# A change to a kernel

A Trainium2 kernel in raw Bass. Each change is traced through the code before it is run; then its result is given, and at the end why.

## The inputs

From the reference program:

~~~python
kernel_name = 'mk_gps_d1_gnn_r8_49f28c'
~~~

The reference program's inputs, by name, type and shape:

~~~text
x: float32 [1250, 512]
src: int32 [40000]
dst: int32 [40000]
L0_gnn_W1: float32 [512, 1024]
L0_gnn_att_src1: float32 [8, 128]
L0_gnn_att_dst1: float32 [8, 128]
L0_gnn_b1: float32 [1024]
L0_gnn_W2: float32 [1024, 512]
L0_gnn_att_src2: float32 [8, 64]
L0_gnn_att_dst2: float32 [8, 64]
L0_gnn_b2: float32 [512]
L0_mix_w_qkv: float32 [512, 1536]
L0_mix_ln_gamma: float32 [512]
L0_mix_ln_beta: float32 [512]
L0_mix_w_out: float32 [512, 512]
L0_mix_b_out: float32 [512]
L0_ffn_router_w: float32 [64, 512]
L0_ffn_w1: float32 [256, 512]
L0_ffn_b1: float32 [256]
L0_ffn_w2: float32 [512, 256]
L0_ffn_b2: float32 [512]
~~~

## The kernel

This version passes the check below. Parts that the changes do not touch are left out, as marked.

~~~python
from contextlib import ExitStack
import concourse.bass as bass
from concourse import mybir
F32 = mybir.dt.float32
BF16 = mybir.dt.bfloat16
I32 = mybir.dt.int32
I16 = mybir.dt.int16
U16 = mybir.dt.uint16
U32 = mybir.dt.uint32
ALU = mybir.AluOpType
ACT = mybir.ActivationFunctionType
AX = mybir.AxisListType.X
R = 125
BANK = 512
# ... lines 15 to 20 left out
class Semaphores:
    def __init__(self, nc):
        self.nc, self.held, self.old = nc, [], []
    def new(self, name):
# ... lines 25 to 29 left out
        for sem in sems:
# ... lines 31 to 41 left out
        self.N, self.D = x.shape
        self.T = self.N // R
        self.E = src.shape[0]
        self.ET = self.E // R
        self.H, self.C1 = att.shape
        self.C2 = att2.shape[1]
# ... lines 48 to 56 left out
class Chain:
    def __init__(self, engine, sem, base=0):
        self.engine, self.sem, self.base, self.n = engine, sem, base, 0
    def at(self, base):
        self.base, self.n = base, 0
    def __call__(self, instruction):
        self.n += 1
        instruction.then_inc(self.sem, 1)
        self.engine.wait_ge(self.sem, self.base + self.n)
# ... lines 66 to 76 left out
class Counting:
    G, BASE = 2, 16
    W = 28
    BEFORE = 13
    NB = 10
    TOFF = 2048
    def __init__(self, s, ctx, nc):
# ... lines 84 to 88 left out
        def sb(name, shape, dt=F32):
            return ctx.enter_context(nc.sbuf_tensor(name, shape, dt))
# ... lines 91 to 121 left out
def project(nc, s, cnt, src, dst, x, w1, wqkv, att_src1, att_dst1, w2, att_src2, att_dst2, arena, arena2, WQKV, QK, V, CT, ident,
            identb, adcol, w2att, h1_dram, rows_dram):
    T, KC, H, D, C1, C2, HC, N, ET = s.T, s.KC, s.H, s.D, s.C1, s.C2, s.HC, s.N, s.ET
    G, DIG, BASE, W, NB = cnt.G, cnt.DIG, cnt.BASE, cnt.W, cnt.NB
# ... lines 126 to 136 left out
    with ExitStack() as ctx:
        def sb(name, shape, dt=F32):
            return ctx.enter_context(nc.sbuf_tensor(name, shape, dt))
        def ps(name, shape, dt=F32):
            return ctx.enter_context(nc.psum_tensor(name, shape, dt))
        def sem(name):
            return s.sems.new(name)
        xs = [sb(f"x_in{i}", [R, D]) for i in range(2)]
        xn = [sb(f"xn{i}", [R, D]) for i in range(2)]
        pieces = []
        def part(of, at, p, n):
# ... lines 148 to 163 left out
        rows = part(arena2, 7 * HC2, 2 * H, N)
        att1, watt = sb("att1_T", [128, 2 * H]), sb("w1_att", [128, KC, 2 * H])
        stat, mv = sb("ln_stat", [R, 2, 6]), sb("ln_mean_var", [R, 2, 2])
        rstd, var_eps, scratch = (sb(f"ln_{n}", [R, 2]) for n in ("rstd", "var_eps", "scratch"))
# ... lines 168 to 185 left out
        xn_ready, xT_done, xT_out, qk_done, qk_out, h1_done, h1_out, v_done, v_out = (sem(n) for n in (
# ... lines 187 to 261 left out
        def _(dve):
# ... lines 263 to 274 left out
            def normalise(u):
                if u:
                    dve.wait_ge(root_done, u)
                else:
                    root_guess(dve, link, rstd[:, :], var_eps[:, :], mv[:, :, 1])
                    newton(dve, link, rstd[:, :], var_eps[:, :], scratch[:, :])
                for i in range(2):
                    if u:
                        dve.wait_ge(xT_done, 2 * u - 1 + i)
                    dve.tensor_scalar(xn[i][:, :], xs[i][:, :], mv[:, i, 0:1], rstd[:, i:i + 1], ALU.subtract, ALU.mult)\
                       .then_inc(xn_ready, 1)
                dve.wait_ge(xn_ready, 2 * u + 2)
# ... lines 287 to 384 left out
        def _(act):
# ... lines 386 to 393 left out
            def keep_xT(t):
                u, i = divmod(t, 2)
                act.wait_ge(xT_done, t + 1)
                if u >= 2:
                    act.wait_ge(row_done, u - 1)
                act.activation(xT[u % 2][:, :, i * R:(i + 1) * R], (p_v if t == 1 else p_xT)[:, 0:KC * R].rearrange("p (k r) -> p k r", k=KC),
                               ACT.Copy).then_inc(xT_out, 1)
# ... lines 401 to 422 left out
            def keep_counts(a):
                act.wait_ge(unpacked_ready, a + 1)
                act.activation(CT[:, :, a * P2:(a + 1) * P2], unpacked.rearrange("p g j c -> p (g j) c"), ACT.Copy,
                               accum_out=cnt.found[:, a:a + 1]).then_inc(counts_out, 1)
# ... lines 427 to 461 left out
        def _(pe):
            def turn(t):
                pe.wait_ge(xn_ready, t + 1)
                if t > 1:
                    pe.wait_ge(xT_out, t)
                to = p_v if t == 1 else p_xT
                for k in range(KC):
                    last = pe.transpose(to[:, k * R:(k + 1) * R], xn[t % 2][:, k * 128:(k + 1) * 128], ident[0:R, 0:R])
                last.then_inc(xT_done, 1)
# ... lines 471 to 586 left out
def general_path(nc, s, cnt, CT):
    T, ET, N = s.T, s.ET, s.N
    COLS = [(k * 4 * R, min(4 * R, (T - 4 * k) * R)) for k in range(3)]
    flag = cnt.wrong_i[0:1, 0:1]
    with ExitStack() as ctx:
        def sb(name, shape, dt=F32):
            return ctx.enter_context(nc.sbuf_tensor(name, shape, dt))
        sem = s.sems.new
# ... lines 595 to 600 left out
        onehot, used, done, out, key_ready, begun, iotas, pool_chain = (sem(f"general_{n}") for n in (
# ... lines 602 to 657 left out
def attend(nc, s, x, gamma, beta, w_out, b_out, QK, V, CT, weights, arena, ident, identb, rows_dram, mask_dram, oT_dram, wc_dram,
           x_bias_dram, h1_dram, pair0, peaks, adcol, as8, as2, shift_dram, shift_rows, rstd, var_eps, scratch, last_heads, opened):
    T, KC, H, D, N = s.T, s.KC, s.H, s.D, s.N
    M = 2 * D // 128
    C = D // H
    PAIRS = H // 2
# ... lines 664 to 669 left out
    RING = 4
    HALF = T // 2
# ... lines 672 to 679 left out
    with ExitStack() as ctx:
        def sb(name, shape, dt=F32):
            return ctx.enter_context(nc.sbuf_tensor(name, shape, dt))
        def ps(name, shape, dt=F32):
            return ctx.enter_context(nc.psum_tensor(name, shape, dt))
        sem = s.sems.new
# ... lines 686 to 688 left out
        bias = weights[0:R, at_w:at_w + D]
# ... lines 690 to 693 left out
        last = L[:, H:H + 2, :].rearrange("p a n -> p (a n)").bitcast(BF16)
        cb = last[:, 0:N].rearrange("p (t r) -> p t r", t=T)
        mk = [last[:, N:2 * N], last[:, 2 * N:3 * N]]
        junk = [last[:, 3 * N:4 * N], sb("see_1_junk", [R, N], BF16)[:, :]]
        gcol, bcol = sb("mix_gamma", [128, KC]), sb("mix_beta", [128, KC])
        mean_m, one_row = sb("mix_mean", [128, 128]), sb("one_row", [1, R])
        at = [sb(f"relu_scores{i}", [R, 2, 2, P2]) for i in range(RING)]
        oT = [sb(f"mix_heads_T{i}", [128, PAIRS, P2]) for i in range(2)]
        bcolb = oT[1][:, :, 0:R]
        stat, mv = sb("mix_stat", [R, 6]), sb("mix_mv", [R, 2])
# ... lines 704 to 706 left out
        rows, tiny, minus_big = shift_rows[1][0:2 * H, 0, :], *(small[:, i:i + 1] for i in range(2))
        p_s = [ps(f"p_scores{i}", [R, BANK]) for i in range(4)]
        p_o = [ps(f"p_heads{i}", [128, BANK]) for i in range(2)]
# ... lines 710 to 721 left out
        see_done, seen, tiny_ready, logs_ready, cols_ready, shift_rows_done, shift_rows_out, shift_stored, shift_chain = (sem(n) for n in (
# ... lines 723 to 807 left out
        def _(act):
# ... lines 809 to 817 left out
            def mask_part(t, half):
# ... lines 819 to 824 left out
                act.activation(mk[t % 2][:, half * HALF * R:(half + 1) * HALF * R].rearrange("p (t r) -> p t r", r=R),
                               p_mb[:, 0:HALF * RS].rearrange("p (t r) -> p t r", r=RS)[:, :, 0:R], ACT.Identity, scale=BIG,
                               bias=minus_big[:, 0:1]).then_inc(mask_ready if half else mask_half, 1)
# ... lines 828 to 850 left out
            for j in opened.WEIGHTS:
                act.wait_ge(first_added[j], 1)
                act.activation(QK[j][0:R, :], QK[j][0:R, :], ACT.Exp, bias=as2[:, j, 0:1]).then_inc(first_weights, 1)
            act.wait_ge(first_weights, len(opened.WEIGHTS))
        @block.vector
        def _(dve):
            mix, count = Chain(dve, mix_chain), Chain(dve, count_chain)
# ... lines 858 to 862 left out
            def keep_bias():
                dve.wait_ge(bias_done, 1)
                dve.tensor_copy(bias, p_y[0:R, :]).then_inc(bias_out, 1)
            def stats(t):
                dve.wait_ge(back_done, t + 1)
                mix(dve.bn_stats(stat[:, :], p_y[0:R, :]))
                dve.sem_inc(stats_read, 1)
                mix(dve.bn_aggr(mv[:, :], stat[:, :]))
                root_guess(dve, mix, rstd[:, t:t + 1], var_eps[:, t:t + 1], mv[:, 1:2])
                dve.sem_inc(guess_ready, 1)
            def self_loops(t):
                own = CT[:, t, t * R:(t + 1) * R]
# ... lines 875 to 879 left out
            def see(t, h):
# ... lines 881 to 887 left out
                dve.sem_inc(turns, 1)
                dve.tensor_tensor_reduce(out=junk[n % 2], in0=a_src[:, h, :], in1=mk[t % 2], scale=1.0, scalar=-3.0e38, op0=ALU.add,
                                         op1=ALU.max, accum_out=peaks[:, t, h:h + 1]).then_inc(see_done, 1)
            def shift_columns():
# ... lines 892 to 897 left out
                dve.sem_inc(cols_ready, 1)
                dve.tensor_scalar(as8[0:R, :, :], a, 1.0 - SLOPE, None, ALU.mult)
                link(dve.tensor_scalar(as2[:, :, :], a, SLOPE, None, ALU.mult))
            def shift_part(k):
                t0, t1 = SHIFTS[k]
                dve.wait_ge(shift_rows_done, k + 1)
                dve.tensor_copy(rows[:, t0 * R:t1 * R], p_m[0:2 * H, 0:(t1 - t0) * R]).then_inc(shift_rows_out, 1)
            def scale_log(t):
                dve.wait_ge(logs_ready, t + 1)
                count(dve.scalar_tensor_tensor(L[:, t, :], L[:, t, :], BIG, L[:, t, :], ALU.mult, ALU.min))
                dve.sem_inc(logs_scaled, 1)
# ... lines 909 to 913 left out
            def first_log_counts(j):
                dve.wait_ge(first_made[j], 1)
                dve.tensor_tensor(QK[j][0:R, :], QK[j][0:R, :], L[:, j, :], ALU.add).then_inc(first_added[j], 1)
# ... lines 917 to 950 left out
            dve.sem_inc(seen, 1)
# ... lines 952 to 957 left out
            dve.tensor_copy(oT[(STEPS - 1) % 2][:, PAIRS - 1, :], p_o[q % 2][:, 0:P2]).then_inc(o_out, 1)
            dve.wait_ge(o_out, q + 1)
        @block.tensor
        def _(pe):
# ... lines 962 to 994 left out
            def heads_back(t):
                step, i = divmod(t, 2)
                pe.wait_ge(o_out, PAIRS * (step + 1))
# ... lines 998 to 1050 left out
def gat_sums(nc, s, layer, C, haug, result_of, as8, as2, shift_dram, logs, p, rows, first=None, ffn=None):
    T, N, H = s.T, s.N, s.H
    PAIRS = H // 2
    W = C + 1
    BOTH = 2 * W <= BANK // 3
    OW = 2 * W if BOTH else W
    PB = BANK // OW
    NB = -(-T // PB)
# ... lines 1059 to 1063 left out
    with ExitStack() as ctx:
        def sb(name, shape, dt=F32):
            return ctx.enter_context(nc.sbuf_tensor(f"{name}_{layer}", shape, dt))
        def sem(name):
            return s.sems.new(f"{name}_{layer}")
        total, inv = sb("total", [R, T]), sb("inv_total", [R, T])
        p_o = [[ctx.enter_context(nc.psum_tensor(f"p_sums{i}{b}_{layer}", [128, BANK], F32)) for b in range(NB)] for i in range(2)]
# ... lines 1071 to 1073 left out
        exponents_ready, logits, weights, used, inv_ready, sums_out, evac_chain = (sem(n) for n in (
            "exponents_ready", "logits_ready", "weights_ready", "weights_used", "inv_total_ready", "sums_out",
            "evac_chain"))
        s.sems.begin_at(T, used)
        s.sems.begin_at(2 * T, sums_out)
# ... lines 1079 to 1084 left out
            EARLY = opened.BY_DMA
        else:
            READY, EARLY = 0, ()
# ... lines 1088 to 1093 stand in the diff
        s.sems.clear_old()
        block = ctx.enter_context(nc.Block())
        @block.sync
        def _(sp):
            def load(h, i):
                sp.dma_start(rows[i].rearrange("p q n -> p (q n)"), shift_dram[ds(h, 1), :].to_broadcast([128, 2 * N]))\
                  .then_inc(rows_loaded[i], 16)
            if first:
                by_rows(sp, h1_loaded, haug[:, 1, :, :].rearrange("p t w -> p (t w)"), h1_dram[1].rearrange("r t w -> r (t w)"))
                for u in range(1, PAIRS):
                    sp.wait_ge(exponents_ready, (2 * u - 1) * T)
                    load(2 * u, 0)
                    if u + 1 < PAIRS:
                        sp.wait_ge(h1_loaded, 32 * u)
                        if u + 2 == PAIRS:
# ... lines 1109 to 1115 left out
            else:
# ... lines 1117 to 1127 left out
                sp.dma_start(f.gnn_bias[:, :], gnn_bias[None, :].to_broadcast([R, s.D])).then_inc(last_loaded, 16)
                sp.dma_start(f.b2b[:, :], ffn_b2[None, :].to_broadcast([R, s.D])).then_inc(last_loaded, 16)
                with nc.allow_non_contiguous_dma(reason="one short vector, once"):
                    sp.dma_start(f.b1c[:, :], ffn_b1.rearrange("(f p) -> p f", p=128)).then_inc(last_loaded, 16)
                sp.wait_ge(last_loaded, 32 * T + 48)
        @block.vector
        def _(dve):
            link = Chain(dve, evac_chain)
            LINKS = NB
            def exponents(u, i, j, made=1):
# ... lines 1138 to 1141 left out
                dve.scalar_tensor_tensor(p[j], rows[i][:, 0, :], as8[:, j, ds(h, 1)], rows[i][:, 1, :], ALU.add, ALU.max)\
                   .then_inc(exponents_ready, made)
            def plus_log_count(h, j):
                dve.wait_ge(exponents_ready, h * T + j + 1)
                dve.tensor_tensor(p[j][0:R, :], p[j][0:R, :], logs[0:R, j, :], ALU.add).then_inc(logits, 1)
            def inverse_totals(h, i):
                link.at(h * LINKS)
                own = i * W if BOTH else 0
                dve.wait_ge(used, (h + 2) * T)
                dve.wait_ge(sums_out, (h + 2) * T)
                for b, (d0, d1) in enumerate(banks):
                    sums = p_o[i][b][0:R, 0:(d1 - d0) * OW].rearrange("p (d w) -> p d w", w=OW)[:, :, own:own + W]
# ... lines 1154 to 1159 stand in the diff
                    for j in range(T):
                        if first and i == 0 and READY and j + LA in opened.MADE:
                            pass
# ... lines 1163 to 1170 left out
            if READY:
                dve.sem_inc(exponents_ready, READY)
                dve.sem_inc(logits, len(opened.ADDED))
            for j in range(READY, LA):
                exponents(0, 0, j, 1 + (READY > 0 and j + 1 in opened.MADE))
            pair(0, first=True)
# ... lines 1177 to 1183 stand in the diff
                for i in range(2):
                    for j in BY_DMA:
                        if first and i == 0 and j in EARLY:
                            continue
                        pool.wait_ge(exponents_ready, (2 * u + i) * T + j + 1)
                        pool.sem_inc(turns, 1)
                        pool.dma_start(p[j], logs[:, j, :], accum_op=ALU.add).then_inc(added[j], 16)
            if READY:
                pair(0, first=True)
            with pool.Fori(1 if READY else 0, PAIRS) as u:
                pair(u)
        @block.scalar
        def _(act):
            def exp(h, j, first=False):
                if j in EARLY:
                    if not first:
                        act.wait_ge(added[j], 16 * h)
                elif j in BY_DMA:
                    act.wait_ge(added[j], 16 * (h + 1))
                else:
                    act.wait_ge(logits, h * NV + BY_VECTOR.index(j) + 1)
                act.activation(p[j][0:R, :], p[j][0:R, :], ACT.Exp, bias=as2[:, j, ds(h, 1)]).then_inc(weights, 1)
            def result(u, i, d):
                own = i * W if BOTH else 0
                b, at = d // PB, d % PB * OW + own
                act.wait_ge(inv_ready, 2 * u + i + 1)
                act.activation(result_of(u, i, d), p_o[i][b][0:R, at:at + C], ACT.Copy, scale=inv[:, d:d + 1]).then_inc(sums_out, 1)
            def pair(u, first=False):
                for i in range(2):
                    for j in range(T):
                        if not (first and i == 0 and READY and j in opened.WEIGHTS):
                            exp(2 * u + i, j, first and i == 0)
# ... lines 1216 to 1218 left out
            if ffn:
                for n, to in enumerate(f.kept):
                    act.wait_ge(turned, n + 1)
                    b = p_o[n // NB][n % NB][0:128, :] if n else p_o[0][0][0:128, 0:to.shape[1]]
                    act.activation(to, b if n in (0, 3, 4) else b.rearrange("p (k c) -> p k c", c=128), ACT.Copy).then_inc(turned_out, 1)
                for b in range(NB - 1):
                    act.wait_ge(late_done, b + 1)
                    t0, t1 = 4 * b, min(4 * b + 4, T)
                    act.activation(late_rows[:, t0 * R:t1 * R], p_o[1][b + 1][0:2 * LOT, 0:(t1 - t0) * R], ACT.Copy).then_inc(late_out, 1)
            if READY:
                act.sem_inc(weights, len(opened.WEIGHTS))
# ... lines 1230 to 1236 stand in the diff
        def _(pe):
            def head(u, i, values_of):
                h = 2 * u + i
                pe.wait_ge(sums_out, (h + 1) * T)
                for j in range(T):
                    pe.wait_ge(weights, h * T + j + 1)
                    own = 0 if BOTH else i * W
                    values = values_of(u, j, slice(own, own + OW))
                    for d in range(T):
                        last = pe.matmul(p_o[i][d // PB][0:R, d % PB * OW:(d % PB + 1) * OW], p[j][0:R, d * R:(d + 1) * R], values,
                                         start=j == 0 and d % PB == 0, stop=j == T - 1 and (d % PB == PB - 1 or d == T - 1))
                    last.then_inc(used, 1)
            def kept(u, j, part):
                return haug[:, ds(u, 1), j, part].rearrange("p a w -> p (a w)")
# ... lines 1251 to 1257 left out
            else:
                for n, turn in enumerate(f.turns):
                    for k, (_, raw, w) in enumerate(turn):
                        K = raw.shape[0]
# ... lines 1262 to 1276 left out
def second_layer(nc, s, h1, b1, w2att, rows_dram, masks, mask_dram, peaks, spare, w2_sb, hT, haug, f, router_w, ffn_w1, ffn_w2, heads_dram,
                 wc_dram, mix_dram, heads_room, y_room, room, rows_room, rstd, var_eps, scratch, adcol, as8, as2, cols, z, nm, ident,
                 shift_dram, shift_rows):
    T, H, N, C1, C2, K, D = s.T, s.H, s.N, s.C1, s.C2, s.HC // 128, s.D
    D2 = H * C2
    KC = s.KC
    LOT = H // 2
    RING = 3
# ... lines 1285 to 1287 left out
    SIDES, HALF_ROW = 2, 64
# ... lines 1289 to 1292 left out
    with ExitStack() as ctx:
        def sb(name, shape, dt=F32):
            return ctx.enter_context(nc.sbuf_tensor(name, shape, dt))
        def ps(name, shape):
            return ctx.enter_context(nc.psum_tensor(name, shape, F32))
        sem = s.sems.new
        junk = [sb(f"see_2_junk{i}", [R, N], BF16) for i in range(2)]
        WC = sb("mix_w_centred", [128, KC, D])
        sb("end_of_h1", [R, H1_TAIL])
        b1c, stat, mv = sb("b1_columns", [128, K]), sb("late_mix_stat", [R, 2, 6]), sb("late_mix_mean_var", [R, 2, 2])
        rows, a_src = spare[0][0:2 * H, :], spare
# ... lines 1304 to 1326 left out
        x_added, y_stored = ([sem(f"second_{n}{i}") for i in range(RING)] for n in ("x_added", "mix_stored"))
# ... lines 1328 to 1330 left out
        def _(sp):
            def load(h):
# ... lines 1333 to 1338 left out
                sp.dma_start(a_src[h % 2], rows_dram[h:h + 1, :].to_broadcast([128, N])).then_inc(src_loaded[h % 2], 16)
# ... lines 1340 to 1345 left out
            def store(t):
                sp.wait_ge(x_added[t % RING], 16 * (t // RING + 1))
# ... lines 1348 to 1360 left out
            sp.dma_start(rows_dram, rows[0:H, :]).then_inc(stored, 16)
# ... lines 1362 to 1375 left out
            for i in range(RING):
                sp.wait_ge(y_stored[i], 32 * len(range(i, T, RING)))
            sp.dma_start(shift_rows[0].rearrange("p q n -> p (q n)"), shift_dram[0:1, :].to_broadcast([128, 2 * N])).then_inc(rows_loaded, 16)
# ... lines 1379 to 1386 left out
        def _(pool):
            pool.wait_ge(T_done, K)
            pool.memset(columns[:, :, :, :, C2:C2 + 1], 1.0).then_inc(ones_ready, 1)
            pool.wait_ge(guess_ready, 1)
            newton(pool, Chain(pool, root_chain), rstd[:, T - 2:T], var_eps[:, T - 2:T], scratch[:, T - 2:T])
            pool.sem_inc(roots_ready, 1)
            for t in range(T):
                pool.wait_ge(y_out, t + 1)
                pool.dma_start(y[t % RING], mix_dram[t * R:(t + 1) * R, :], accum_op=ALU.add).then_inc(x_added[t % RING], 16)
            pool.wait_ge(ones_ready, 1)
        @block.scalar
        def _(act):
# ... lines 1399 to 1402 left out
            def keep_product(t):
                act.wait_ge(y_done, t + 1)
                if t >= RING:
                    act.wait_ge(y_stored[t % RING], 32 * (t // RING))
                if t == T - 2:
                    act.wait_ge(roots_ready, 1)
                act.activation(y[t % RING], p_y[t % 2], ACT.Copy, scale=rstd[:, t:t + 1]).then_inc(y_out, 1)
            act.wait_ge(loaded, 16)
            for k in range(K):
# ... lines 1412 to 1414 left out
                act.activation(hT[k][:, c2:c2 + w2], p_t[k % 2][2][:, 0:w2], ACT.Relu, bias=b1c[:, k:k + 1]).then_inc(T_act, 1)
            for b, (c0, w) in enumerate(CB):
                act.wait_ge(row_done, b + 1)
                act.activation(rows[:, c0:c0 + w], p_a[b][HALF_ROW:HALF_ROW + 2 * H, 0:w], ACT.Copy).then_inc(part_out, 1)
# ... lines 1419 to 1430 left out
        def _(dve):
# ... lines 1432 to 1436 left out
            def late_stats():
# ... lines 1438 to 1443 left out
                dve.sem_inc(guess_ready, 1)
            def score_rows(b):
# ... lines 1446 to 1448 left out
                dve.tensor_tensor(rows[:, c0:c0 + w], rows[:, c0:c0 + w], p_a[b][0:2 * H, 0:w], ALU.add).then_inc(row_out, 1)
            def see(h, t):
# ... lines 1451 to 1458 left out
                dve.sem_inc(turns, 1)
                dve.tensor_tensor_reduce(out=junk[n % 2][:, :], in0=row, in1=masks[t], scale=1.0,
                                         scalar=-3.0e38, op0=ALU.add, op1=ALU.max, accum_out=peaks[:, t, h:h + 1]).then_inc(seen, 1)
# ... lines 1462 to 1468 left out
            for h in range(H):
# ... lines 1470 to 1475 left out
                if h % LOT == LOT - 1:
# ... lines 1477 to 1482 left out
                    dve.sem_inc(cols_ready, 1)
        @block.tensor
        def _(pe):
            def product(t):
                step, i = divmod(t, 2)
                if t == 0:
                    pe.wait_ge(wc_loaded, 16)
                    pe.wait_ge(guess_ready, 1)
                if i == 0:
                    pe.wait_ge(oT_loaded[step % 2], 16 * (step // 2 + 1))
                if t >= 2:
                    pe.wait_ge(y_out, t - 1)
                for k in range(KC):
                    last = pe.matmul(p_y[t % 2], oT[step % 2][:, k, i * R:(i + 1) * R], WC[:, k, :], start=k == 0, stop=k == KC - 1)
                last.then_inc(y_done, 1)
            def turn(k):
                if k >= 2:
                    pe.wait_ge(T_act, k - 1)
                    pe.wait_ge(T_vec, k - 1)
                for t in range(T):
                    at = k % 2 * (C1 + 1)
                    last = pe.transpose(p_t[k % 2][t // 4][:, t % 4 * R:(t % 4 + 1) * R], h1[:, k // 2, t, at:at + C1], ident[0:R, 0:R])
                last.then_inc(T_done, 1)
# ... lines 1506 to 1511 left out
            def score_rows(b):
                c0, w = CB[b]
                for k in range(K):
                    at = k % SIDES * HALF_ROW
# ... lines 1516 to 1549 left out
def lot_rows(pe, p_r, cols, h0, h1, ident, banks, done):
    lot = h1 - h0
    for b, (t0, t1) in enumerate(banks):
        for t in range(t0, t1):
            last = pe.transpose(p_r[b][0:2 * lot, (t - t0) * R:(t - t0 + 1) * R], cols[:, t, h0:h1, :].rearrange("p h q -> p (h q)"),
                                ident[0:R, 0:R])
        last.then_inc(done, 1)
class FfnTiles:
    def __init__(self, s, raw, spare):
        D, KC, NE, F = s.D, s.KC, s.NE, s.F
# ... lines 1560 to 1563 left out
        self.w2_raw = raw[:, self.KF * D:self.KF * D + KC * F].rearrange("p (k n) -> p k n", k=KC)
    def transposed(self, s, sb, mix_room):
        D, KC, NE, F, KF = s.D, s.KC, s.NE, s.F, self.KF
# ... lines 1567 to 1572 stand in the diff
                         for f in range(KF)]
                      + [[(self.w2T[:, f, k * 128:(k + 1) * 128], self.w2_raw[:, k, f * 128:(f + 1) * 128], 128) for k in range(KC)]
                         for f in range(KF)])
        self.kept = ([self.rT[:, :, :].rearrange("p k e -> p (k e)")]
                     + [self.w1T[:, :, f * 128:(f + 1) * 128] for f in range(KF)]
                     + [self.w2T[:, f, :] for f in range(KF)])
def residual_and_ffn(nc, s, x1, f, ident, arena, work, out):
    T, D, KC, N, NE, F = s.T, s.D, s.KC, s.N, s.NE, s.F
# ... lines 1581 to 1588 stand in the diff
            return ctx.enter_context(nc.sbuf_tensor(f"ffn_{name}", shape, dt))
        def ps(name, shape, dt=F32):
            return ctx.enter_context(nc.psum_tensor(f"p_ffn_{name}", shape, dt))
        def sem(name):
            return s.sems.new(f"ffn_{name}")
        xT = arena[:, 0:KC * N].rearrange("p (k n) -> p k n", k=KC)
        hT = arena[:, KC * N:(KC + KF) * N].rearrange("p (f n) -> p f n", f=KF)
        at = (KC + KF) * N
# ... lines 1597 to 1606 stand in the diff
        iota_i, iota_e = sb("iota_i", [R, NE], I32), sb("iota_e", [R, NE])
        upper, onesb = sb("earlier", [R, R], BF16), sb("ones_bf16", [R, R], BF16)
        zero, zero_ready = sb("zero_rows", [R, BANK], BF16), sem("zero_ready")
        p_x = [ps(f"x{i}", [128, BANK]) for i in range(2)]
        p_l = ps("logits", [128, BANK])
        p_h = [ps(f"h{i}", [128, BANK]) for i in range(5)]
        def h_bank(g, k):
# ... lines 1614 to 1622 stand in the diff
        stored = [sem(f"stored{i}") for i in range(RING)]
        s.sems.clear_old()
        block = ctx.enter_context(nc.Block())
        @block.sync
        def _(sp):
            for t in range(T):
                sp.wait_ge(fin_ready, t + 1)
                by_rows(sp, stored[t % RING], out[t * R:(t + 1) * R, :], fin[t % RING])
            for i in range(RING):
                sp.wait_ge(stored[i], 32 * len(range(i, T, RING)))
        @block.gpsimd
        def _(pool):
            link = Chain(pool, pool_chain)
            pool.memset(zero[:, :], 0.0).then_inc(zero_ready, 1)
            link(pool.iota(iota_i[:, :], [[1, NE]], base=0, channel_multiplier=0))
            link(pool.tensor_copy(iota_e[:, :], iota_i[:, :]))
            link(pool.memset(onesb[:, :], 1.0))
# ... lines 1640 to 1646 stand in the diff
        @block.tensor
        def _(pe):
            def turn(t):
                pe.wait_ge(xn_ready, t + 1)
# ... lines 1651 to 1657 stand in the diff
                pe.wait_ge(xT_out, t1)
                if g:
                    pe.wait_ge(logits_out, g)
                for t in range(t0, t1):
                    for k in range(KC):
                        last = pe.matmul(p_l[0:R, (t - t0) * NE:(t - t0 + 1) * NE], xT[:, k, t * R:(t + 1) * R], f.rT[:, k, :],
                                         start=t == t0 and k == 0, stop=t == t1 - 1 and k == KC - 1)
                last.then_inc(l_done, 1)
            def hidden(g, m):
                t0, t1 = GROUPS[g]
# ... lines 1668 to 1672 left out
            def product(t):
                if t >= RING:
                    pe.wait_ge(y_out, t - RING + 1)
                pe.wait_ge(h_out, 1 if t == 0 else 2 if t < RING - 1 else NG)
                for m in range(KF):
                    last = pe.matmul(p_h[t % RING][0:R, :], hT[:, m, t * R:(t + 1) * R], f.w2T[:, m, :], start=m == 0, stop=m == KF - 1)
                last.then_inc(y_done, 1)
            def positions():
                pe.wait_ge(consts, 1)
                pe.wait_ge(chosen, 2)
                pe.wait_ge(xT_out, T)
                for b, (t0, t1) in enumerate(((0, 8), (8, T))):
                    to = p_x[b][0:R, 0:(t1 - t0) * NE].rearrange("p (t n) -> p t n", n=NE)
                    pe.matmul(to, upper[:, :], selb[:, t0:t1, :], start=True, stop=False, skip_group_check=True)
                    for e in range(t1 - 1):
                        first = max(e + 1, t0)
                        last = pe.matmul(to[:, first - t0:t1 - t0, :], onesb[:, :],
                                         selb[:, e, None, :].to_broadcast([R, t1 - first, NE]), start=False, stop=e == t1 - 2,
                                         skip_group_check=True)
                last.then_inc(pos_done, 1)
            def keep_warm(times):
                for _ in range(times):
                    pe.matmul(p_h[4][0:R, :], zero[:, 0:R], zero[:, :], start=True, stop=True)
            pe.wait_ge(zero_ready, 1)
            keep_warm(WARM_UP)
            for t in range(*GROUPS[0]):
                turn(t)
# ... lines 1700 to 1749 stand in the diff
                act.activation(logits[:, t0:t1, :].rearrange("p t n -> p (t n)"), p_l[0:R, 0:(t1 - t0) * NE], ACT.Copy)\
                   .then_inc(logits_out, 1)
            def gelu(g):
                t0, t1 = GROUPS[g]
                act.wait_ge(h_done, g + 1)
# ... lines 1755 to 1804 stand in the diff
                link(last)
                link(dve.tensor_scalar(neg_top[:, t0:t1], best[:, t0:t1, 0], -1.0, None, ALU.mult))
                dve.sem_inc(top_ready, 1)
# ... lines 1808 to 1811 left out
                which = iota_e[:, None, :].to_broadcast([R, t1 - t0, NE])
                dve.tensor_tensor(sel[:, t0:t1, :], which, best_f[:, t0:t1, 0:1].to_broadcast([R, t1 - t0, NE]), ALU.is_equal)
                link(dve.tensor_tensor(one[:, t0:t1, :], which, best_f[:, t0:t1, 1:2].to_broadcast([R, t1 - t0, NE]), ALU.is_equal))
                link(dve.tensor_tensor(selb[:, t0:t1, :], sel[:, t0:t1, :], one[:, t0:t1, :], ALU.add))
                dve.sem_inc(chosen, 1)
            def plus_bias(t):
                dve.wait_ge(y_done, t + 1)
                if t >= RING:
                    dve.wait_ge(fin_ready, t - RING + 1)
                dve.tensor_tensor(yb[t % RING], p_h[t % RING][0:R, :], f.b2b[:, :], ALU.add).then_inc(y_out, 1)
            def result(t):
                dve.wait_ge(y_out, t + 1)
                dve.wait_ge(x1_ready, t + 1)
                if t >= RING:
# ... lines 1826 to 1843 stand in the diff
                                                float(CAP), probs[:, t0:t1, :].rearrange("p t n -> p (t n)"), ALU.is_lt, ALU.mult)
# ... lines 1845 to 1853 stand in the diff
               a["L0_ffn_router_w"], a["L0_ffn_w1"])
    N, D, T, H = s.N, s.D, s.T, s.H
    def scratch(name, shape, dt=F32):
        return nc.dram_tensor(name, shape, dt, kind="Internal").ap()
    rows1, rows2 = scratch("a_src1_rows", [H, N]), scratch("a_src2_rows", [H, N])
    mask, mix = scratch("mask", [N, N], BF16), scratch("x_plus_mix", [N, D])
    W1A, W2A = s.C1 + 1, s.C2 + 1
    h1_dram = scratch("h1_rows", [H // 2, R, T, 2 * W1A])
    shift_rows = scratch("shift_rows", [H, 2 * N])
    heads_dram, wc_dram = scratch("mix_heads", [T // 2, 128, s.KC, 2 * R]), scratch("mix_w", [128, s.KC, D])
    with ExitStack() as ctx:
        def sb(name, shape, dt=F32):
            return ctx.enter_context(nc.sbuf_tensor(name, shape, dt))
        ident, identb = sb("ident", [128, 128]), sb("ident_bf16", [128, 128], BF16)
# ... lines 1868 to 1871 left out
        x1 = weights[0:R, 0:T * D].rearrange("p (t n) -> p t n", t=T)
        counts_work = sb("counts_then_work", [128, T * N // 2])
        CT = counts_work[0:R, :].bitcast(U16).rearrange("p (t n) -> p t n", t=T)
        peaks = sb("largest_a_src", [R, T, H])
        mix_rstd, mix_var_eps, mix_scratch = (sb(f"mix_{n}", [R, T]) for n in ("rstd", "var_eps", "scratch"))
        pair0 = weights[0:R, 0:T * 2 * W1A].rearrange("p (t w) -> p t w", t=T)
        as8, as2 = sb("a_src_times_rest", [128, T, H]), sb("a_src_times_slope", [R, T, H])
        with nc.sbuf_tensor("weights_then_logs", [128, T * N], F32) as arena, \
                nc.sbuf_tensor("weights_then_shift_rows", [128, 4 * N], F32) as arena2, \
                nc.sbuf_tensor("work", [128, T // 2 * N], F32) as work:
            logs = arena[:, :].rearrange("p (t n) -> p t n", t=T)
            rows = [arena2[:, i * 2 * N:(i + 1) * 2 * N].rearrange("p (q n) -> p q n", q=2) for i in range(2)]
            HALF = T // 2
            tiles = [work[:, j * N:(j + 1) * N] for j in range(HALF)] + [counts_work[:, j * N:(j + 1) * N] for j in range(HALF)]
# ... lines 1886 to 1900 left out
            with nc.sbuf_tensor("masks_then_mix_rows", [128, T * D], F32) as masks_mix:
                hT, spare = tiles[0:s.HC // 128], tiles[s.HC // 128:]
                masks = [masks_mix[0:R, :].bitcast(BF16)[:, t * N:(t + 1) * N] for t in range(T - 2)]
                with nc.sbuf_tensor("h1", [R, H // 2, T, 2 * W1A], F32) as h1:
                    gat_sums(nc, s, 1, s.C1, h1,
                             lambda u, i, d: h1[:, ds(u, 1), d, i * W1A:i * W1A + s.C1].rearrange("p a c -> p (a c)"),
                             as8, as2, shift_rows, logs, tiles, rows, (h1_dram, pair0, a["L0_gnn_W2"], w2_sb, last_heads, opened))
                s.sems.start_over()
                with nc.sbuf_tensor("h2", [R, H // 2, T, 2 * W2A], F32) as h2, ExitStack() as late:
                    def late_sb(name, shape, dt=F32):
                        return late.enter_context(nc.sbuf_tensor(name, shape, dt))
                    cols, z, nm = late_sb("shift_columns_2", [R, T, H, 2]), late_sb("peak_score_2", [R, T, H]), late_sb("neg_max_2", [R, T, H])
                    f = FfnTiles(s, arena2[:, 2 * N:4 * N], weights[:, T * D:])
                    with nc.sbuf_tensor("last_masks", [R, 2, N], BF16) as last_masks:
                        second_layer(nc, s, h1, a["L0_gnn_b1"], w2att, rows2, masks + [last_masks[:, i, :] for i in range(2)], mask, peaks, spare,
                                     w2_sb, hT, h2, f, a["L0_ffn_router_w"], a["L0_ffn_w1"], a["L0_ffn_w2"], heads_dram, wc_dram, mix,
                                     weights[:, s.HC // 128 * D:s.HC // 128 * D + s.KC * 2 * R], weights[0:R, T * D + D:T * D + 2 * D],
                                     arena2[:, 0:2 * N], arena2[:, 2 * N:3 * N], mix_rstd, mix_var_eps, mix_scratch, adcol2, as8, as2, cols, z, nm,
# ... lines 1919 to 1924 stand in the diff
                    residual_and_ffn(nc, s, x1, f, ident, arena, work, out)
_INS = ["x", "src", "dst", "L0_gnn_W1", "L0_gnn_att_src1", "L0_gnn_att_dst1", "L0_gnn_b1", "L0_gnn_W2",
        "L0_gnn_att_src2", "L0_gnn_att_dst2", "L0_gnn_b2", "L0_mix_w_qkv", "L0_mix_ln_gamma", "L0_mix_ln_beta",
# ... lines 1928 to 1941 left out
~~~

## The check

Each version is built for the chip and then run in the instruction-level simulator with its race detector on. The run must end, and the outputs must be finite and agree with the reference within bounds. A version can fail by a data race, a semaphore race, a deadlock, NaN or inf, wrong values, a read of memory that it has not written, or a refusal by the build. The simulator fills memory that was never written with NaN and refuses most reads of bytes that still belong to an earlier tile.

## Change 1, to the kernel above

~~~diff
--- before.py
+++ after.py
@@ -1088,6 +1088,7 @@
             mix_dram, gnn_bias, ffn_b1, ffn_b2, f, ident, cols = ffn
             late_rows = sb("late_shift_rows", [H, N])
             LOT = H // 2
+            early_chain = sem("early_rows_chain")
             turned, turned_out, last_loaded, late_done, late_out, late_stored = (sem(n) for n in (
                 "ffn_weights_turned", "ffn_weights_out", "x_plus_mix_loaded", "late_rows_done", "late_rows_out", "late_rows_stored"))
             s.sems.begin_at(16, rows_loaded[0])
@@ -1154,6 +1155,21 @@
                     link(dve.tensor_scalar(total[:, d0:d1], sums[:, :, C], 1e-16, None, ALU.add))
                 dve.reciprocal(inv[:, :], total[:, :]).then_inc(inv_ready, 1)
                 assert link.n == LINKS
+            def rows_without_last_head():
+                part = slice(0, f.early)
+                done = Chain(dve, early_chain)
+                dve.wait_ge(last_loaded, 32 * T + 48)
+                for d in range(T):
+                    dve.wait_ge(sums_out, H * T + d + 1)
+                    last = dve.tensor_tensor_reduce(out=f.x1[:, d, part], in0=f.x1[:, d, part], in1=f.gnn_bias[:, part], scale=1.0,
+                                                    scalar=-3.0e38, op0=ALU.add, op1=ALU.max, accum_out=f.peaks[:, 0, d:d + 1])
+                done(last)
+                for d in range(T):
+                    last = dve.tensor_tensor(f.mix[:, d, part], f.mix[:, d, part], f.x1[:, d, part], ALU.add)
+                done(last)
+                for d in range(T):
+                    last = dve.bn_stats(f.stat[:, d, 0, :], f.mix[:, d, part])
+                done(last)
             def pair(u, first=False, last=False):
                 for i in range(2):
                     h = 2 * u + i
@@ -1177,7 +1193,14 @@
             with dve.Fori(1, PAIRS - 1) as u:
                 pair(u)
             pair(PAIRS - 1, last=True)
+            if ffn:
+                rows_without_last_head()
             inverse_totals(H - 1, 1)
+            own = W if BOTH else 0
+            dve.wait_ge(inv_ready, H)
+            for d in range(1, T, 2):
+                b, at = d // PB, d % PB * OW + own
+                dve.tensor_scalar(result_of(PAIRS - 1, 1, d), p_o[1][b][0:R, at:at + C], inv[:, d:d + 1], None, ALU.mult).then_inc(sums_out, 1)
         @block.gpsimd
         def _(pool):
             def pair(u, first=False):
@@ -1230,7 +1253,7 @@
             pair(0, first=True)
             with act.Fori(1, PAIRS) as u:
                 pair(u)
-            for d in range(T):
+            for d in range(0, T, 2):
                 result(PAIRS - 1, 1, d)
             act.wait_ge(sums_out, (H + 2) * T)
         @block.tensor
@@ -1567,6 +1590,8 @@
         self.rT, self.w1T, self.w2T = sb("router_T", [128, KC, NE]), sb("ffn_w1_T", [128, KC, F]), sb("ffn_w2_T", [128, KF, D])
         self.b1c, self.b2b = sb("ffn_b1", [128, KF]), sb("ffn_b2", [R, D])
         self.gnn_bias = sb("gnn_bias_rows", [R, D])
+        self.stat, self.peaks = sb("last_stat", [R, s.T, 2, 6]), sb("last_peaks", [R, 2, s.T])
+        self.early = (s.H - 1) * s.C2
         self.mix = mix_room.rearrange("p (t n) -> p t n", t=s.T)
         self.turns = ([[(self.rT[:, k, :], self.r_raw[:, k * 128:(k + 1) * 128], NE) for k in range(KC)]]
                       + [[(self.w1T[:, k, f * 128:(f + 1) * 128], self.w1_raw[:, f, k * 128:(k + 1) * 128], 128) for k in range(KC)]
@@ -1581,8 +1606,9 @@
     KF = F // 128
     GROUPS = ((0, T - 8), (T - 8, T - 4), (T - 4, T))
     NG = len(GROUPS)
+    LOTS = (GROUPS[0], (T - 8, T))
     RING = 4
-    WARM_UP, BETWEEN = 20, 16
+    WARM_UP = 10
     mix = f.mix
     with ExitStack() as ctx:
         def sb(name, shape, dt=F32):
@@ -1597,10 +1623,11 @@
         logits, probs, sel, one = (arena[0:R, at + i * T * NE:at + (i + 1) * T * NE].rearrange("p (t n) -> p t n", t=T) for i in range(4))
         selb = arena[0:R, at + 4 * T * NE:at + 4 * T * NE + T * NE // 2].bitcast(BF16).rearrange("p (t n) -> p t n", t=T)
         rows = [work[0:R, i * D:(i + 1) * D] for i in range(2 * RING + 3)]
-        yb, fin, xn, junk = rows[0:RING], rows[RING:2 * RING], rows[2 * RING:2 * RING + 2], rows[2 * RING + 2]
+        yb, fin, junk = rows[0:RING], rows[RING:2 * RING], rows[2 * RING + 2]
+        xn = fin
         ls_peak, ls_neg, ls_sums, ls_logs = (sb(f"log_softmax_{n}", [R, T]) for n in ("peak", "neg_peak", "sums", "logs"))
-        stat, mv = sb("stat", [R, T, 6]), sb("mean_var", [R, T, 2])
-        rstd, var_eps, scratch, shift = (sb(n, [R, T]) for n in ("rstd", "var_eps", "scratch", "shift"))
+        mv = sb("mean_var", [R, T, 2])
+        rstd, var_eps, scratch = (sb(n, [R, T]) for n in ("rstd", "var_eps", "scratch"))
         neg_top, total, inv, gate = (sb(n, [R, T]) for n in ("neg_top", "total", "inv_total", "gate"))
         best, best_i = sb("best", [R, T, 8]), sb("best_index", [R, T, 8], U32)
         best_f = sb("best_index_f", [R, T, 2])
@@ -1614,9 +1641,9 @@
             t0, t1 = GROUPS[g]
             w = (t1 - t0) * R
             return p_h[2 * g - 1 + k][:, 0:w] if g else p_h[0][:, k * w:(k + 1) * w]
-        (neg_ready, exps_done, logs_ready, root_ready, xn_ready, xT_done, xT_out, l_done, logits_out,
+        (neg_ready, exps_done, logs_ready, lse_ready, xn_ready, xT_done, xT_out, l_done, logits_out,
          h_done, h_out, top_ready, probs_ready, chosen, pos_done, y_done, y_out, fin_ready, consts, x1_ready, chain, pool_chain) = (
-            sem(n) for n in ("neg_peak_ready", "exps_done", "logs_ready", "root_ready", "xn_ready", "xT_done", "xT_out",
+            sem(n) for n in ("neg_peak_ready", "exps_done", "logs_ready", "log_sum_exp_ready", "xn_ready", "xT_done", "xT_out",
                              "logits_done", "logits_out", "h_done", "h_out", "top_ready", "probs_ready",
                              "chosen_ready", "positions_done", "y_done", "y_out", "result_ready", "constants_ready", "x1_ready",
                              "vec_chain", "pool_chain"))
@@ -1640,7 +1667,7 @@
             link(pool.affine_select(out=upper[:, :], in_=onesb[:, :], compare_op=ALU.is_gt, fill=0.0, base=0,
                                     pattern=[[1, R]], channel_multiplier=-1))
             pool.sem_inc(consts, 1)
-            pool.wait_ge(logs_ready, 1)
+            pool.wait_ge(lse_ready, 1)
             pool.wait_ge(xn_ready, T)
             for t in range(T):
                 pool.tensor_scalar(mix[:, t, :], mix[:, t, :], ls_logs[:, t:t + 1], None, ALU.subtract).then_inc(x1_ready, 1)
@@ -1651,7 +1678,7 @@
                 if t >= 2:
                     pe.wait_ge(xT_out, t - 1)
                 for k in range(KC):
-                    last = pe.transpose(p_x[t % 2][:, k * R:(k + 1) * R], xn[t % 2][:, k * 128:(k + 1) * 128], ident[0:R, 0:R])
+                    last = pe.transpose(p_x[t % 2][:, k * R:(k + 1) * R], xn[t % RING][:, k * 128:(k + 1) * 128], ident[0:R, 0:R])
                 last.then_inc(xT_done, 1)
             def router(g):
                 t0, t1 = GROUPS[g]
@@ -1700,50 +1727,30 @@
             router(0)
             for m in range(KF):
                 hidden(0, m)
-            keep_warm(BETWEEN)
-            for t in range(*GROUPS[1]):
-                turn(t)
-            router(1)
-            t0, t1 = GROUPS[2]
+            for g in range(1, NG):
+                for t in range(*GROUPS[g]):
+                    turn(t)
+                router(g)
             for m in range(KF):
                 hidden(1, m)
-                for t in range(t0 + 2 * m, t0 + 2 * m + 2):
-                    turn(t)
-            router(2)
+            positions()
             for m in range(KF):
                 hidden(2, m)
-            for t in range(RING):
-                product(t)
-            positions()
-            for t in range(RING, T):
+            for t in range(T):
                 product(t)
         @block.scalar
         def _(act):
-            def exps(g):
-                t0, t1 = GROUPS[g]
-                act.wait_ge(neg_ready, g + 1)
-                for t in range(t0, t1):
-                    if t:
-                        act.wait_ge(exps_done, t)
-                    act.activation(junk, x1[:, t, :], ACT.Exp, bias=ls_neg[:, t:t + 1], accum_out=ls_sums[:, t:t + 1])\
-                       .then_inc(exps_done, 1)
-            def normalise(t):
-                if t >= 2:
-                    act.wait_ge(xT_done, t - 1)
-                act.activation(xn[t % 2], mix[:, t, :], ACT.Identity, scale=rstd[:, t:t + 1], bias=shift[:, t:t + 1])\
-                   .then_inc(xn_ready, 1)
+            def exp(t):
+                if t in (LOTS[0][0], LOTS[1][0]):
+                    act.wait_ge(neg_ready, 1 if t < LOTS[1][0] else 2)
+                if t:
+                    act.wait_ge(exps_done, t)
+                act.activation(junk, x1[:, t, :], ACT.Exp, bias=ls_neg[:, t:t + 1], accum_out=ls_sums[:, t:t + 1])\
+                   .then_inc(exps_done, 1)
             def keep_xT(t):
                 act.wait_ge(xT_done, t + 1)
                 act.activation(xT[:, :, t * R:(t + 1) * R], p_x[t % 2][:, 0:KC * R].rearrange("p (k r) -> p k r", k=KC), ACT.Copy)\
                    .then_inc(xT_out, 1)
-            def tiles(g):
-                t0, t1 = GROUPS[g]
-                act.wait_ge(root_ready, g + 1)
-                normalise(t0)
-                for t in range(t0, t1):
-                    if t + 1 < t1:
-                        normalise(t + 1)
-                    keep_xT(t)
             def keep_logits(g):
                 t0, t1 = GROUPS[g]
                 act.wait_ge(l_done, g + 1)
@@ -1755,50 +1762,50 @@
                 for m in range(KF):
                     last = act.activation(hT[:, m, t0 * R:t1 * R], h_bank(g, m), ACT.Gelu, bias=f.b1c[:, m:m + 1])
                 last.then_inc(h_out, 1)
-            exps(0)
-            tiles(0)
-            exps(1)
-            keep_logits(0)
-            tiles(1)
-            exps(2)
-            act.wait_ge(exps_done, T)
-            act.activation(ls_logs[:, :], ls_sums[:, :], ACT.Ln).then_inc(logs_ready, 1)
-            keep_logits(1)
-            tiles(2)
-            gelu(0)
-            gelu(1)
-            keep_logits(2)
-            gelu(2)
-            for b, (t0, t1) in enumerate(((0, T - 4), (T - 4, T))):
+            def probabilities(b, t0, t1):
                 act.wait_ge(top_ready, b + 1)
                 for t in range(t0, t1):
                     last = act.activation(probs[:, t, :], logits[:, t, :], ACT.Exp, bias=neg_top[:, t:t + 1],
                                           accum_out=total[:, t:t + 1])
                 last.then_inc(probs_ready, 1)
+            for g, (t0, t1) in enumerate(GROUPS):
+                for t in range(t0, t1):
+                    keep_xT(t)
+                for t in range(t0, t1):
+                    exp(t)
+                keep_logits(g)
+            probabilities(0, 0, T - 4)
+            probabilities(1, T - 4, T)
+            act.wait_ge(exps_done, T)
+            act.activation(ls_logs[:, :], ls_sums[:, :], ACT.Ln).then_inc(logs_ready, 1)
+            for g in range(NG):
+                gelu(g)
         @block.vector
         def _(dve):
             link = Chain(dve, chain)
             def stats(g):
-                t0, t1 = GROUPS[g]
+                t0, t1 = LOTS[g]
+                w = t1 - t0
+                own = slice(f.early, D)
+                new, both = x1[:, t0:t1, own], mix[:, t0:t1, own]
+                link(dve.tensor_tensor(new, new, f.gnn_bias[:, None, own].to_broadcast([R, w, D - f.early]), ALU.add))
+                dve.tensor_reduce(f.peaks[:, 1, t0:t1], new, AX, ALU.max)
+                link(dve.tensor_tensor(both, both, new, ALU.add))
+                dve.tensor_tensor(ls_peak[:, t0:t1], f.peaks[:, 0, t0:t1], f.peaks[:, 1, t0:t1], ALU.max)
                 for t in range(t0, t1):
-                    last = dve.tensor_tensor_reduce(out=x1[:, t, :], in0=x1[:, t, :], in1=f.gnn_bias[:, :], scale=1.0, scalar=-3.0e38,
-                                                    op0=ALU.add, op1=ALU.max, accum_out=ls_peak[:, t:t + 1])
+                    last = dve.bn_stats(f.stat[:, t, 1, :], mix[:, t, own])
+                link(last)
+                for t in range(t0, t1):
+                    last = dve.bn_aggr(mv[:, t, :], f.stat[:, t, :, :])
                 link(last)
                 link(dve.tensor_scalar(ls_neg[:, t0:t1], ls_peak[:, t0:t1], -1.0, None, ALU.mult))
                 dve.sem_inc(neg_ready, 1)
-                for t in range(t0, t1):
-                    last = dve.scalar_tensor_tensor(mix[:, t, :], x1[:, t, :], ls_neg[:, t:t + 1], mix[:, t, :], ALU.add, ALU.add)
-                link(last)
-                for t in range(t0, t1):
-                    last = dve.bn_stats(stat[:, t, :], mix[:, t, :])
-                link(last)
-                for t in range(t0, t1):
-                    last = dve.bn_aggr(mv[:, t, :], stat[:, t, :])
-                link(last)
                 root_guess(dve, link, rstd[:, t0:t1], var_eps[:, t0:t1], mv[:, t0:t1, 1])
                 newton(dve, link, rstd[:, t0:t1], var_eps[:, t0:t1], scratch[:, t0:t1])
-                link(dve.scalar_tensor_tensor(shift[:, t0:t1], mv[:, t0:t1, 0], -1.0, rstd[:, t0:t1], ALU.mult, ALU.mult))
-                dve.sem_inc(root_ready, 1)
+            def normalise(t):
+                if t >= RING:
+                    dve.wait_ge(xT_done, t - RING + 1)
+                dve.tensor_scalar(xn[t % RING], mix[:, t, :], mv[:, t, 0:1], rstd[:, t:t + 1], ALU.subtract, ALU.mult).then_inc(xn_ready, 1)
             def choose(t0, t1):
                 for t in range(t0, t1):
                     last = dve.max(best[:, t, :], logits[:, t, :])
@@ -1826,18 +1833,21 @@
                     dve.wait_ge(stored[t % RING], 32 * (t // RING))
                 dve.scalar_tensor_tensor(fin[t % RING], yb[t % RING], gate[:, t:t + 1], mix[:, t, :], ALU.mult, ALU.add)\
                    .then_inc(fin_ready, 1)
-            for g in range(NG):
+            for g in range(len(LOTS)):
                 stats(g)
+                for t in range(*LOTS[g]):
+                    normalise(t)
             dve.wait_ge(consts, 1)
             dve.wait_ge(logits_out, 2)
             choose(0, T - 4)
             dve.wait_ge(logits_out, NG)
             choose(T - 4, T)
+            dve.wait_ge(logs_ready, 1)
+            link(dve.tensor_tensor(ls_logs[:, :], ls_logs[:, :], ls_peak[:, :], ALU.add))
+            dve.sem_inc(lse_ready, 1)
             dve.wait_ge(probs_ready, 2)
             link(dve.tensor_tensor(probs[:, :, :], probs[:, :, :], selb[:, :, :], ALU.mult))
             link(dve.reciprocal(inv[:, :], total[:, :]))
-            for t in range(3):
-                plus_bias(t)
             dve.wait_ge(pos_done, 1)
             for b, (t0, t1) in enumerate(((0, 8), (8, T))):
                 last = dve.scalar_tensor_tensor(probs[:, t0:t1, :].rearrange("p t n -> p (t n)"), p_x[b][0:R, 0:(t1 - t0) * NE],
@@ -1845,9 +1855,10 @@
             link(last)
             link(dve.tensor_reduce(gate[:, :], probs[:, :, :], AX, ALU.add))
             link(dve.tensor_tensor(gate[:, :], gate[:, :], inv[:, :], ALU.mult))
+            plus_bias(0)
             for t in range(T):
-                if t + 3 < T:
-                    plus_bias(t + 3)
+                if t + 1 < T:
+                    plus_bias(t + 1)
                 result(t)
 def gps_layer(nc, a, out):
     s = Shapes(nc, a["x"], a["src"], a["L0_gnn_W1"], a["L0_gnn_att_src1"], a["L0_gnn_att_src2"], a["L0_mix_w_out"],
@@ -1919,6 +1930,7 @@
                                      ident, shift_rows, rows)
                     s.sems.start_over()
                     f.transposed(s, late_sb, masks_mix[0:R, :])
+                    f.x1 = x1
                     gat_sums(nc, s, 2, s.C2, h2,
                              lambda u, i, d: x1[:, d:d + 1, ds((2 * u + i) * s.C2, s.C2)].rearrange("p a c -> p (a c)"),
                              as8, as2, shift_rows, logs, tiles, rows, None, (mix, a["L0_gnn_b2"], a["L0_ffn_b1"], a["L0_ffn_b2"], f, ident, cols))
~~~

### Trace

1. Inventory, in diff order.
 - `early_chain` semaphore, under `ffn`.
 - DVE `rows_without_last_head`: `f.x1`, `f.mix`, `f.gnn_bias`, `f.peaks[:,0]`, `f.stat[:,:,0]`; waits on `last_loaded` and `sums_out`.
 - After `inverse_totals(H-1,1)`: DVE evacuates odd `d` of the last head from `p_o[1]`, both layers, incrementing `sums_out`.
 - ACT evacuates only even `d`.
 - `FfnTiles`: `stat`, `peaks`, `early`.
 - Residual part: `LOTS`, `xn = fin`, `stat` and `shift` removed, `root_ready` becomes `lse_ready`, PE and ACT reordered, `normalise` moved to DVE, `ls_peak` added into `ls_logs`, `plus_bias` one tile ahead.
 - Caller: `f.x1 = x1`.

2. Sizes. `h_bank(0,k)` places KF=2 slices of `(T-8)*125` in one 512-column bank, so T-8 is at most 2. Even T and three groups give T=10. `p_h[t % RING][0:R, :]` added to `f.b2b` gives D=512. The transposes of `h1[..., at:at+C1]` into 128 rows fit C1=128, hence H=8 and C2=64 if H*C2=D. Layer 2: W=65, `BOTH` since 130<=170, OW=130, PB=3, NB=4. Layer 1: W=129, not `BOTH`, OW=129, PB=3, NB=4. Both layers fill eight banks with `p_o`.

3. Is the count in `rows_without_last_head` right? `sums_out` begins at 2T=20 and each head adds 10. Heads 0..6 leave it at 90. Head 6 moves it from 80 to 90, so `H*T+d+1` = 81 for d=0 and 90 for d=9. Only ACT increments then, in d order. The last head's results need `inv_ready` 8, which follows on DVE. The columns are `0:448`, heads 0..6. The count closes.

4. Operands there: `last_loaded` 32*10+48=368 equals the SP's own final wait, so bias and mix are present. Each pass has `done(last)` before the next reads it, and DVE is a strict FIFO according to the Trainium skill's ScalarE page and PSUM page. `bn_stats` takes 448 elements here and 64 later. Each record is six wide like the passing one, and `bn_aggr` takes two records. The unequal split relies on the counts the records carry; nothing printed contradicts that. `f.x1` is set before the call.

5. Can a `sums_out` wait be met by different increments? PE waits at most H*T=80. DVE's waits are at most 90 and precede its own increments. ACT's final wait is 100: 90 plus five ACT increments (d=0,2,4,6,8) and five DVE ones (1,3,5,7,9). Only all ten meet it. No semaphore race.

6. Do the two evacuations meet in PSUM? DVE: `dve.wait_ge(inv_ready, H)`, then `dve.tensor_scalar(result_of(PAIRS - 1, 1, d), p_o[1][b][0:R, at:at + C], ...)` with `b = d // PB`. ACT: `act.wait_ge(inv_ready, 2 * u + i + 1)`, which is 8 as well, then reads `p_o[1][b][0:R, at:at + C]`.
 - d=0 on ACT: bank 0 of `p_o[1]`, partitions 0-124. d=1 on DVE: also bank 0, columns 195..258 against 65..128 in layer 2.
 - Middle: d=3 on DVE and d=4 on ACT are both in bank 1. d=6 on ACT and d=7 on DVE are both in bank 2. Last: d=9 on DVE is alone in bank 3.
 Both engines are released by the same reciprocal increment, and no wait lies between the d=0 and d=1 reads. The Trainium skill's PSUM page says that ScalarE and VectorE reads of one bank and quadrant at once collide, even at disjoint columns, and return mostly wrong data. The split is by parity rather than by bank, so no line separates them. It occurs in layer 1 first, since the code is not under `ffn`. Destination columns differ by `d`, so SBUF has no overlap.

7. Does the printed code elsewhere tolerate such a pair? `inverse_totals` reads `p_o` and ACT waits for `inv_ready`; second-layer ACT uses `p_t[k % 2][2]`; attend signals `stats_read` right after its bank read. No printed line has unordered ACT and DVE reads in one bank.

8. Residual statistics: LOTS are (0,2) and (2,10). Columns 448:512 receive bias, their maximum goes to `peaks[:,1]`, and `ls_peak` combines both. Links separate the dependent steps. `neg_ready` reaches 1 then 2; `exp(0)` waits 1, `exp(2)` waits 2. ACT reads x1 tiles 0,1 while DVE changes 2..9: disjoint.

9. `xn = fin`, four slots. `normalise(4)` waits `xT_done` 1 and `normalise(9)` waits 6, so slot reuse follows the transpose. `fin` writes come after `pos_done`, behind every turn. Closed.

10. Deadlock test. PE turns 0,1; ACT keeps them, runs exps 0,1 and `keep_logits(0)`; `router(1)` finds `logits_out` 1. Turn 6 needs `xT_out` 5, present after ACT kept 2..5. ACT then passes `keep_logits(1)`, freeing turns 8 and 9. DVE chooses after `logits_out` 2 and 3. `positions` waits `chosen` 2, ACT's probabilities wait `top_ready` 1 and 2. Ln gives `logs_ready`; DVE adds the peak and gives `lse_ready` to Pool; gelu waits h_done, then products. `plus_bias(t+1)` for t=3 needs `fin_ready` 1, already made by `result(0)`. No cycle; lines inside `hidden` are left out.

11. Values: mix now keeps the peak, and Pool subtracts log plus peak, the same result. LayerNorm is unaffected by the constant. Product banks 0..3 wait h_out 1, 2, 2, 3 after gelu's reads. New tiles add 560 bytes per partition in late space, while `stat` and `shift` give back 280 later; the total cannot be formed.

12. Weighing: counts, slots and arithmetic close. One place stays open, the parity split of the last head, where ACT and DVE read the same `p_o[1]` banks after a common release. The expected first failure is that bank conflict in layer 1, in the data-race class. The remaining doubt is whether the detector flags two reads.

Verdict before the run: it fails with a data race (chance of passing: 42 in 100).

### Result

The version failed with a data race.

~~~text
PsumBankConflict: PSUM bank conflict (core 0): Activation READ(p_sums10_1) and the earlier DVE READ(p_sums10_1) both use PSUM bank 4, partitions 0-31, and nothing orders them: the earlier instruction is DVE instruction #666 and engine Activation is only synchronized with DVE instructions through #665.
Prior Instruction I-5415 : DVE TensorScalarPtr wait:S[inv_total_ready_1]>=8 out=[dt.float32@h1_set+8127:[[10320, 125], [1, 128]]] in=[dt.float32@p_sums10_1_set+129:[[512, 125], [1, 128]], dt.float32@inv_total_1_set+1:[[10, 125], [1, 1]]] op0=AluOpType.mult reverse0=False op1=AluOpType.bypass reverse1=False apply_transpose=False is_tensor_scalar_addr=False is_scalar_tensor_tensor=False is_tensor_tensor_scan=False negate_second_output=False  update:S[sums_out_1]++1
Current Instruction I-5942 : ACT Activation wait:S[inv_total_ready_1]>=8 out=[dt.float32@h1_set+7869:[[10320, 125], [1, 128]]] in=[dt.float32@p_sums10_1_set:[[512, 125], [1, 128]], 0, dt.float32@inv_total_1_set:[[10, 125], [1, 1]], 0] func=ActivationFunctionType.Copy  update:S[sums_out_1]++1
~~~

## Trying a fix

Step 6 of the trace found this. The message's DVE read, at offset 129 of `p_sums10_1`, is d=1, and the Activation read, at offset 0, is d=0. Both wait for `inv_total_ready_1` 8, and DVE #666 is unordered. The split must follow `d // PB`, on both engines.

~~~diff
--- before.py
+++ after.py
@@ -1199,5 +1199,5 @@
             own = W if BOTH else 0
             dve.wait_ge(inv_ready, H)
-            for d in range(1, T, 2):
+            for d in [d for d in range(T) if d // PB % 2 == 1]:
                 b, at = d // PB, d % PB * OW + own
                 dve.tensor_scalar(result_of(PAIRS - 1, 1, d), p_o[1][b][0:R, at:at + C], inv[:, d:d + 1], None, ALU.mult).then_inc(sums_out, 1)
@@ -1254,5 +1254,5 @@
             with act.Fori(1, PAIRS) as u:
                 pair(u)
-            for d in range(0, T, 2):
+            for d in [d for d in range(T) if d // PB % 2 == 0]:
                 result(PAIRS - 1, 1, d)
             act.wait_ge(sums_out, (H + 2) * T)
~~~

DVE takes d=3,4,5,9 in banks 1 and 3 of `p_o[1]`; ACT takes d=0,1,2,6,7,8 in banks 0 and 2. No bank is shared after the reciprocal, in either layer. Six plus four increments still bring `sums_out` from 90 to 100. The main risk is what the first failure hid: the early rows of layer 2, the reordered residual part and the new tiles have not yet been shown to pass. Chance of passing: 82 in 100.

The patched version passed the check.

The run confirms the split by `d // PB % 2`, and both edits were tested together. The patched version was not run on a chip. It cures the fault by separating the banks, adds no order, and keeps the two evacuations free to overlap. The split need not follow `d // PB`, as the try says it must: a wait that orders the two engines on each shared bank would also meet the rule, at the cost of that overlap. It gives up only the even share: ACT takes six results and DVE four. The layer 2 rows and the residual part that the forecast named as a risk also pass. The printed lines show no other place to mend.

## Why change 1 failed

The rule comes from the Trainium skill's PSUM page: ScalarE and VectorE need an order between them on one bank and quadrant, even for two reads of different columns.

Before change 1, ACT alone evacuated the results, and DVE's reads of the totals preceded the reciprocal that released ACT.

A chip would be harmed if the reads overlap, which the shared release invites: that page reports `PSUM_COLLISION` and mostly wrong data.

The trace in hindsight. The forecast was right, and by the real cause. Step 6 decided it, and step 12 named layer 1. Step 6 gave only layer 2's columns; the layer 1 reads start at 0 and 129.

Step 4 cites the wrong page in "strict FIFO according to the Trainium skill's ScalarE page"; the statement rests on the TensorE and PSUM pages.

The result settles step 12's doubt: the detector flags two reads. Step 2's derived T = 10 and W = 129 fit the message's 10320 = 4 * 10 * 258.

Step 4's unequal `bn_stats` pieces rested on a guess, and step 10 on left-out lines in `hidden`; the patched version keeps both, so the simulator accepts them.

To carry over. When an evacuation of packed PSUM banks is split between ScalarE and VectorE behind one common semaphore, compute the bank of each index for both engines. Give each bank and quadrant to one engine, or order the two engines' accesses to it. Disjoint columns and reads on both sides do not make an unordered pair on a shared bank and quadrant safe.
